# A change to a kernel

A Trainium2 kernel in raw Bass. Each change is traced through the code before it is run; then its result is given, and at the end why.

## The inputs

The reference program's inputs, by name, type and shape:

~~~text
L0_attn_x: float32 [2, 1024, 256]
L0_attn_Wq: float32 [256, 2048]
L0_attn_Wk: float32 [256, 512]
L0_attn_Wv: float32 [256, 512]
L0_attn_Wo: float32 [2048, 256]
L0_attn_head_scale: float32 [1, 16, 1, 1]
L0_ffn_gamma: float32 [256]
L0_ffn_beta: float32 [256]
L0_ffn_mu: float32 [256, 16, 128]
L0_ffn_scale: float32 [1]
L0_ffn_W1: float32 [16, 256, 64]
L0_ffn_b1: float32 [16, 64]
L0_ffn_W2: float32 [16, 64, 256]
L0_ffn_b2: float32 [16, 256]
~~~

## The kernel

This version passes the check below. Parts that the changes do not touch are left out, as marked.

~~~python
from collections import Counter
from contextlib import ExitStack
import concourse.bass as bass
import numpy as np
from concourse import mybir
F32 = mybir.dt.float32
F32R = mybir.dt.float32r
BF16 = mybir.dt.bfloat16
ALU = mybir.AluOpType
ACT = mybir.ActivationFunctionType
AX_X = mybir.AxisListType.X
P = 128
BANK = 512
# ... lines 14 to 16 left out
PARTS = ((0, 0), (0, 1), (1, 0))
def plan_attention(sequences, heads, groups):
    plan, deferred, later = [], [], []
# ... lines 20 to 22 left out
    def settle():
        plan.extend(deferred)
        deferred[:] = later
        later.clear()
    def weights(who, n):
        plan.append((f"load_q{n % 2}" if who == "q" else f"load_{who}", n))
        if who == "k":
            plan.append(("scale_k", n))
        plan.extend([("weights_hi", who, n), ("weights_lo", who, n)])
    def out_weights(H):
        plan.extend([(kind, H) for kind in ("load_o", "scale_out", "out_hi", "out_lo")])
    def rope(who, n):
        plan.append(("project", who, n))
        deferred.extend([(kind, who, n) for kind in ("take", "swap", "times_cos", "times_sin", "rope_add")])
    def split_rope(who, n):
        plan.extend([("rope_hi", who, n), ("rope_lo", who, n)])
    def top(H, i):
        plan.extend([("scores", H, i), ("max", H, i)])
        deferred.append(("exp", H, i))
    def weigh(H, w, p):
        plan.append(("weigh", H, w, p))
        if p == w:
            deferred.extend([("invert", H, w), ("mixed_hi", H, w), ("mixed_lo", H, w)])
    def output(H, w):
# ... lines 47 to 70 stand in the diff
            i = H - 4
            if n == 0:
                plan.extend([("mu_squares", i), ("mu_fold", i)])
            if n == 3:
                plan.extend([("mu_sums", i), ("mu_taken", i)])
        if H == 12 and n == 0:
            plan.append(("mu_norms",))
        if H == 12 and n == 3:
            plan.append(("mu_inv",))
# ... lines 80 to 102 left out
        if 7 <= r < 7 + pairs:
            j = r - 7
            if n == 0:
                plan.append(("row_unit", j))
            if n == 3:
                plan.extend([("turn_unit", j), ("unit_hi", j), ("unit_lo", j)])
    for step, (H, w, p) in enumerate(flow):
        n = step % len(tiles)
# ... lines 111 to 127 stand in the diff
            for i in {4: (0, 1), 5: (2,), 6: (3,), 7: (4,), 8: (5,)}.get(n, ()):
                top(H + 1, i)
        if n == 5 and group_ahead:
            if place == 1:
                rope("k", G + 1)
            if place == 2:
# ... lines 134 to 140 stand in the diff
            split_rope("k", G + 1)
        if H == 1 and n in (7, 9) and sequences > 1:
            turn_x(1, (n - 7) // 2)
        if step >= 2:
            weigh(*flow[step - 2])
        if n == 3 and H:
            output(H - 1, 3)
# ... lines 148 to 159 left out
def attend(shared, gamma_d, beta_d, row_scale_d, nc, y_sb, slot_vectors, mu_loaded, mu_d, x_d, wq_d, wk_d, wv_d, wo_d, head_scale_d, cos_d, sin_d, ident_d, hidden_d):
    B, N, D = x_d.shape
    DH = P
    HEADS = wq_d.shape[1] // DH
    GROUPS = wk_d.shape[1] // DH
    SHARE = HEADS // GROUPS
    TILES = N // P
    KT = D // P
    SCALE = DH ** -0.5
    PAIR = 2 * P
    assert TILES == 8 and KT == 2 and B == 2 and HEADS == 16
    E, S = mu_d.shape[1:]
    plan = plan_attention(B, HEADS, GROUPS)
    kinds, at = {}, {}
    for item in plan:
        at[item] = kinds.get(item[0], 0)
        kinds[item[0]] = at[item] + 1
    def count(kind, *which):
# ... lines 178 to 184 stand in the diff
    for item in plan:
        if item[0] == "scores" or item[0] in BANKS:
            n = banks_of(item)
            place = (place + n - 1) // n * n % 4
# ... lines 189 to 199 left out
    with ExitStack() as ctx:
        def sb(name, shape, dt=F32):
            return ctx.enter_context(nc.sbuf_tensor(name, shape, dt))
        def psum(name, shape, dt=F32):
            return ctx.enter_context(nc.psum_tensor(name, shape, dt))
        def sem(name):
            return ctx.enter_context(nc.semaphore(name))
        xT = (shared["xT"], sb("xT_1", [P, 2, KT, N], F32R))
        rows, units, ident, gamma, beta = (
            shared[name] for name in ("rows", "units", "ident", "gamma", "beta"))
        norms, inv_mu, ffn_scale = (shared[name] for name in ("norms", "inv_mu", "scale"))
# ... lines 211 to 219 stand in the diff
        rotated = sb("rotated", [P, N])
        cos_part = sb("cos_part", [P, 2, N])
        raw_k = sb("raw_k", [P, KT, DH])
        raw_v = sb("raw_v", [P, KT, DH])
        raw_q = sb("raw_q", [P, 2, KT, DH])
        raw_o = sb("raw_o", [P, D])
        wk_sb = sb("wk_sb", [P, 2, KT, DH], F32R)
# ... lines 227 to 235 stand in the diff
        row_sum = sb("row_sum", [P, 2, TILES])
        inv_sum = sb("inv_sum", [P, 2, TILES])
        bn = sb("bn", [P, 2, 6])
        mean_var = sb("mean_var", [P, TILES, 2])
# ... lines 240 to 246 left out
        row_factor = sb("row_factor", [P, TILES])
        ring = psum("ring", [P, 4 * BANK])
        turned = psum("turned", [P, 2, BANK])
# ... lines 250 to 257 stand in the diff
                engine.wait_ge(done[kind], count(kind, *which))
        def ring_cols(item, start, width):
            lo = ring_at[item] * BANK + start
            return ring[:, lo:lo + width]
        def sequence(who, n):
            return n // (HEADS if who == "q" else GROUPS)
        def columns(who, n):
            first = n % (HEADS if who == "q" else GROUPS) * DH
# ... lines 266 to 274 left out
        x_rows = x_d.rearrange("b (t p) d -> b p t d", p=P)
        wq_cols = wq_d.rearrange("(t c) n -> c t n", c=P)
        wk_cols = wk_d.rearrange("(t c) n -> c t n", c=P)
        wv_cols = wv_d.rearrange("(t c) n -> c t n", c=P)
        wo_rows = wo_d.rearrange("(h d) n -> d h n", d=DH)
# ... lines 280 to 289 stand in the diff
                    sp.dma_start(raw_k[:, :, :], wk_cols[:, :, columns("k", n)]).then_inc(done[kind], 16)
                if kind == "load_v":
                    (n,) = which
                    wait_stage(sp, "weights_lo", "v", n - 1)
                    sp.dma_start(raw_v[:, :, :], wv_cols[:, :, columns("v", n)]).then_inc(done[kind], 16)
                if kind in ("load_q0", "load_q1"):
                    (n,) = which
                    wait_stage(sp, "weights_lo", "q", n - 2)
                    sp.dma_start(raw_q[:, n % 2], wq_cols[:, :, columns("q", n)]).then_inc(done[kind], 16)
                if kind == "swap":
# ... lines 300 to 305 stand in the diff
                    (H,) = which
                    wait_stage(sp, "out_lo", H - 1)
                    sp.dma_start(raw_o[:, :], wo_rows[:, H % HEADS, :]).then_inc(done[kind], 16)
                if kind == "turn_exps" and tuple(which) == (2, 0, 0):
                    sp.dma_start(slot_vectors[:, :, :], mu_d.rearrange("(c p) e s -> p c (e s)", p=P)).then_inc(mu_loaded, 16)
                    sp.dma_start(gamma[:, :], gamma_d.rearrange("(a d) -> a d", a=1).broadcast_to([P, D])).then_inc(row_consts_loaded, 16)
                    sp.dma_start(beta[:, :], beta_d.rearrange("(a d) -> a d", a=1).broadcast_to([P, D])).then_inc(row_consts_loaded, 16)
# ... lines 313 to 327 stand in the diff
                        pe.wait_ge(done["add_output"], count("add_output", *which))
                    if kind == "mu_sums":
                        pe.wait_ge(done["mu_taken"], count("mu_taken", *which))
                    if kind == "turn_unit":
                        pe.wait_ge(done["unit_lo"], count("unit_lo", *which))
            for item in plan:
                kind, *which = item
                if kind == "mu_sums":
                    (i,) = which
                    pe.wait_ge(done["mu_fold"], i + 1)
                    pe.wait_ge(unit_ready, 2)
# ... lines 339 to 342 left out
                if kind == "turn_unit":
# ... lines 344 to 346 left out
                    for t in range(2):
                        for c in range(KT):
                            last = nc.tensor.transpose(ring_cols(item, (2 * c + t) * P, P), units[:, t, c * P:(c + 1) * P], ident[:, :])
                    last.then_inc(done[kind], 1)
                if kind == "turn_x":
                    b, c = which
                    pe.wait_ge(x_loaded[b], 16)
                    free_ring(item)
# ... lines 355 to 360 stand in the diff
                    b = sequence(who, n)
                    pe.wait_ge(done["weights_lo"], count("weights_lo", who, n))
                    pe.wait_ge(done["xT_lo"], count("xT_lo", b, KT - 1))
                    free_ring(item)
                    passes = [(c, a, m) for c in range(KT) for a, m in PARTS]
                    for half in range(N // BANK):
                        for k, (c, a, m) in enumerate(passes):
                            last = nc.tensor.matmul(ring_cols(item, half * BANK, BANK), w[:, a, c, :],
# ... lines 369 to 371 left out
                if kind == "turn_v":
                    (G,) = which
                    pe.wait_ge(done["take"], count("take", "v", G))
                    free_ring(item)
                    for t in range(TILES):
                        last = nc.tensor.transpose(ring_cols(item, t * P, P), taken[:, t * P:(t + 1) * P], ident[:, :])
                    last.then_inc(done[kind], 1)
# ... lines 379 to 405 stand in the diff
                    for k, (i, j) in enumerate(blocks):
                        last = nc.tensor.transpose(bank[:, k * P:(k + 1) * P], exps[w][:, i, j * P:(j + 1) * P], ident[:, :])
                    last.then_inc(done[kind], 1)
# ... lines 409 to 429 stand in the diff
                    window = window_at[H, w]
                    pe.wait_ge(done["mixed_lo"], window + 1)
                    pe.wait_ge(done["out_lo"], count("out_lo", H))
                    free_ring(item)
                    for t in range(2):
                        for k, (a, m) in enumerate(PARTS):
                            last = nc.tensor.matmul(ring_cols(item, t * D, D), mixed[:, window % 2, a, t * P:(t + 1) * P],
                                                    wo_sb[:, H % 2, m, :], start=k == 0, stop=k == 2)
# ... lines 438 to 447 stand in the diff
                    act.wait_ge(mu_loaded, 16)
                    if i:
                        act.wait_ge(done["mu_sums"], i)
# ... lines 451 to 460 left out
                if kind == "row_centre":
                    (j,) = which
                    act.wait_ge(done["row_inv_2"], 1)
                    for t in (2 * j, 2 * j + 1):
                        last = nc.scalar.activation(rows[:, t, :], row_of(t), ACT.Identity, bias=row_off_12[:, t:t + 1],
                                                    scale=row_inv_12[:, t:t + 1])
                    last.then_inc(done[kind], 1)
                if kind == "row_normal":
                    (j,) = which
                    act.wait_ge(done["row_centre"], j + 1)
                    for t in (2 * j, 2 * j + 1):
                        nc.scalar.activation(row_of(t), row_of(t), ACT.Identity, bias=row_off_1[:, t:t + 1],
                                             scale=row_inv_1[:, t:t + 1]).then_inc(normal_done, 1)
                if kind == "row_squares":
# ... lines 475 to 478 left out
                    for t in range(2):
                        last = nc.scalar.activation(units[:, t, :], rows[:, 2 * j + t, :], ACT.Square,
                                                    accum_out=row_sq[:, 2 * j + t:2 * j + t + 1])
# ... lines 482 to 485 left out
                if kind == "row_unit":
                    (j,) = which
                    act.wait_ge(done["row_scale"], 1)
                    if j:
                        act.wait_ge(done["turn_unit"], j)
# ... lines 491 to 493 left out
                if kind == "unit_hi":
                    (j,) = which
                    act.wait_ge(done["turn_unit"], j + 1)
                    act.wait_ge(done["project"], max(count(*item) for item in plan if item[0] == "project" and not sequence(*item[1:])))
# ... lines 498 to 500 left out
                if kind == "xT_hi":
                    b, c = which
                    act.wait_ge(done["turn_x"], count("turn_x", b, c))
                    nc.scalar.activation(xT[b][:, 0, c, :], ring_cols(("turn_x", b, c), 0, N), ACT.Copy).then_inc(done[kind], 1)
                if kind == "take":
                    who, n = which
                    act.wait_ge(done["project"], count("project", who, n))
                    earlier = takes.index((who, n)) - 1
                    if earlier >= 0:
                        if takes[earlier][0] == "v":
                            act.wait_ge(done["turn_v"], count("turn_v", takes[earlier][1]))
                        else:
# ... lines 513 to 523 stand in the diff
                    act.wait_ge(done["rope_add"], count("rope_add", who, n))
                    wait_stage(act, "scores", SHARE * (n - 1) - 1 if who == "k" else n - QUERIES, TILES - 1)
                    nc.scalar.activation(dst[:, 0, :], cos_part[:, ropes.index((who, n)) % 2, :], ACT.Copy).then_inc(done[kind], 1)
                if kind == "exp":
                    H, i = which
                    w = i // 2
                    act.wait_ge(done["max"], count("max", H, i))
# ... lines 531 to 545 stand in the diff
                    act.wait_ge(done["weigh"], count("weigh", H, w, w))
                    if window >= 2:
                        act.wait_ge(done["output"], window - 1)
# ... lines 549 to 557 stand in the diff
                steps[0] += 1
            def settle():
                dve.wait_ge(dve_step, steps[0])
            def variances():
                return mean_var[:, :, 1:2].rearrange("p t a -> p (t a)")
            for kind, *which in plan:
                if kind == "mu_taken":
                    (i,) = which
                    dve.wait_ge(done["mu_sums"], i + 1)
                    nc.vector.tensor_copy(norms[:, 2 * i:2 * i + 2], ring_cols(("mu_sums", i), 0, 2)).then_inc(done[kind], 1)
# ... lines 568 to 572 left out
                if kind == "row_stats":
                    (t,) = which
                    dve.wait_ge(done["add_output"], count("add_output", HEADS - 1, 3))
# ... lines 576 to 578 left out
                if kind == "row_vary":
                    settle()
                    nc.vector.tensor_scalar(row_std[:, :], variances(), LN_EPS, None, ALU.add).then_inc(done[kind], 1)
                if kind == "row_inv_1":
# ... lines 583 to 589 left out
                    nc.vector.tensor_scalar(row_std[:, :], row_inv_2[:, :], LN_EPS, None, ALU.add).then_inc(done[kind], 1)
                if kind == "row_inv_2":
# ... lines 592 to 598 left out
                    nc.vector.tensor_tensor(row_off_12[:, :], row_off_1[:, :], row_inv_2[:, :], ALU.mult).then_inc(done[kind], 1)
                if kind == "row_scale":
# ... lines 601 to 606 left out
                    nc.vector.tensor_scalar(row_factor[:, :], row_factor[:, :], ffn_scale[:, 0:1], None, ALU.mult).then_inc(done[kind], 1)
                if kind == "unit_lo":
                    (j,) = which
                    dve.wait_ge(done["unit_hi"], j + 1)
                    cols = slice(2 * j * P, 2 * (j + 1) * P)
                    nc.vector.tensor_tensor(xT[0][:, 1, :, cols], ring_cols(("turn_unit", j), 0, BANK).rearrange("p (c n) -> p c n", c=KT),
                                            xT[0][:, 0, :, cols].bitcast(F32), ALU.subtract).then_inc(done[kind], 1)
                if kind == "xT_lo":
                    b, c = which
# ... lines 616 to 638 stand in the diff
                    wait_stage(dve, "add_output", H - 2, w)
                    nc.vector.reciprocal(inv_sum[:, H % 2, 2 * w:2 * w + 2], row_sum[:, H % 2, 2 * w:2 * w + 2]).then_inc(done[kind], 1)
                if kind == "mixed_lo":
                    H, w = which
                    window = window_at[H, w]
                    dve.wait_ge(done["mixed_hi"], window + 1)
                    nc.vector.tensor_tensor(mixed[:, window % 2, 1, :], mix[:, window % 2, 0:PAIR],
                                            mixed[:, window % 2, 0, :].bitcast(F32), ALU.subtract).then_inc(done[kind], 1)
                if kind == "add_output":
                    H, w = which
                    dve.wait_ge(done["output"], count("output", H, w))
# ... lines 650 to 654 left out
                        last = nc.vector.scalar_tensor_tensor(y_row, ring_cols(("output", H, w), t * D, D), inv_sum[:, H % 2, i:i + 1],
                                                              y_row, ALU.mult, ALU.add)
                    last.then_inc(done[kind], 1)
        @block.gpsimd
        def _(pool):
            nc.gpsimd.memset(unit[:, 0:1], 1.0).then_inc(unit_ready, 1)
            nc.gpsimd.memset(unit[:, 1:2], SCALE).then_inc(unit_ready, 1)
            pool.wait_ge(unit_ready, 2)
            one, score_scale = unit[:, 0:1], unit[:, 1:2]
            for kind, *which in plan:
                if kind == "mu_fold":
                    (i,) = which
                    pool.wait_ge(done["mu_squares"], i + 1)
                    nc.gpsimd.tensor_tensor(units[:, 0, :], units[:, 0, :], units[:, 1, :], ALU.add).then_inc(done[kind], 1)
# ... lines 669 to 676 left out
                if kind == "scale_k":
                    (n,) = which
                    pool.wait_ge(done["load_k"], 16 * count("load_k", n))
                    nc.gpsimd.tensor_tensor(raw_k[:, :, :], raw_k[:, :, :], column(score_scale, raw_k), ALU.mult).then_inc(done[kind], 1)
                if kind in ("weights_hi", "weights_lo"):
                    who, n = which
                    source = {"q": raw_q[:, n % 2], "k": raw_k[:, :, :], "v": raw_v[:, :, :]}[who]
                    w = {"q": wq_sb[:, n % 2], "k": wk_sb, "v": wv_sb}[who]
                if kind == "weights_hi":
                    if who == "k":
                        pool.wait_ge(done["scale_k"], count("scale_k", n))
                    elif who == "v":
# ... lines 689 to 695 stand in the diff
                    nc.gpsimd.tensor_tensor(w[:, 1], source, w[:, 0].bitcast(F32), ALU.subtract).then_inc(done[kind], 1)
# ... lines 697 to 703 stand in the diff
                    (H,) = which
                    pool.wait_ge(done["scale_out"], count("scale_out", H))
                    wait_stage(pool, "output", H - 2, 3)
                    nc.gpsimd.tensor_tensor(wo_sb[:, H % 2, 0], raw_o[:, :], one.broadcast_to([P, D]), ALU.mult).then_inc(done[kind], 1)
                if kind == "out_lo":
                    (H,) = which
                    pool.wait_ge(done["out_hi"], count("out_hi", H))
                    nc.gpsimd.tensor_tensor(wo_sb[:, H % 2, 1], raw_o[:, :], wo_sb[:, H % 2, 0].bitcast(F32), ALU.subtract
                                            ).then_inc(done[kind], 1)
                if kind in ("times_cos", "times_sin", "rope_add", "rope_lo"):
                    who, n = which
                    order = ropes.index((who, n))
# ... lines 716 to 724 stand in the diff
                    nc.gpsimd.tensor_tensor(rotated[:, :], rotated[:, :], sin_sb[:, :], ALU.mult).then_inc(done[kind], 1)
                if kind == "rope_add":
                    pool.wait_ge(done["times_cos"], count("times_cos", who, n))
                    pool.wait_ge(done["times_sin"], count("times_sin", who, n))
                    nc.gpsimd.tensor_tensor(part, part, rotated[:, :], ALU.add).then_inc(done[kind], 1)
                if kind == "rope_lo":
                    dst = kT[:, n % 2] if who == "k" else qT[:, n % QUERIES]
                    pool.wait_ge(done["rope_hi"], count("rope_hi", who, n))
                    nc.gpsimd.tensor_tensor(dst[:, 1, :], part, dst[:, 0, :].bitcast(F32), ALU.subtract).then_inc(done[kind], 1)
def plan_experts(sequences, experts, tiles):
    plan = []
# ... lines 736 to 743 left out
    def output(v, pair):
# ... lines 745 to 751 left out
    def weigh(v, k):
# ... lines 753 to 837 left out
def soft_experts(nc, y_sb, raw_mu, mu_loaded, gamma_d, beta_d, mu_d, scale_d, w1_d, b1_d, w2_d, b2_d, ident_d, out_d):
    B, N, D = out_d.shape
    _, E, S = mu_d.shape
# ... lines 841 to 848 left out
def experts(nc, shared, y_sb, raw_mu, mu_loaded, mu_d, w1_d, b1_d, w2_d, b2_d, out_d):
    B, N, D = out_d.shape
    _, E, S = mu_d.shape
    H = w1_d.shape[2]
    TILES = N // P
    KT = D // P
    ES = E * S
    UNIT = 4
# ... lines 857 to 860 left out
    plan = plan_experts(B, E, TILES)
    kinds, at = {}, {}
    for item in plan:
        at[item] = kinds.get(item[0], 0)
        kinds[item[0]] = at[item] + 1
    def count(kind, *which):
        return at[(kind, *which)] + 1
# ... lines 868 to 873 left out
    with ExitStack() as ctx:
        def sb(name, shape, dt=F32):
            return ctx.enter_context(nc.sbuf_tensor(f"ffn_{name}", shape, dt))
        def psum(name, shape, dt=F32):
            return ctx.enter_context(nc.psum_tensor(f"ffn_{name}", shape, dt))
        def sem(name):
            return ctx.enter_context(nc.semaphore(f"ffn_{name}"))
        mu = sb("mu", [P, 2, KT, ES], F32R)
        ident, gamma, beta, scale, inv_mu = (shared[name] for name in ("ident", "gamma", "beta", "scale", "inv_mu"))
# ... lines 883 to 886 left out
        weights = sb("weights", [P, 2, UNIT, N], F32R)
# ... lines 888 to 892 left out
        hidden = sb("hidden_h", [P, UNIT, S])
# ... lines 894 to 911 left out
        neg_max = sb("neg_max2", [P, 2])
# ... lines 913 to 918 left out
        turned = psum("turned2", [P, 2, BANK])
        small = psum("small", [P, 2, BANK])
        spread_ps = psum("spread", [P, 2, BANK])
        done = {kind: sem(f"{kind}_done") for kind in kinds}
        consts_loaded, w1_loaded, w2_loaded, bias_ones_ready, slot_ones_ready = (
            sem("consts2_loaded"), sem("w1_loaded"), sem("w2_loaded"), sem("bias_ones_ready"), sem("slot_ones_ready"))
        dve_step, stored, normal_done = sem("dve_step2"), sem("stored"), sem("later_normal_done")
# ... lines 926 to 943 left out
        def _(sp):
            sp.dma_start(b1_sb[:, :], b1_d.rearrange("e h -> h e"), allow_slow_non_contiguous=True).then_inc(consts_loaded, 16)
            def load_weights(v):
                e = v % PER * UNIT
                if v:
                    sp.wait_ge(done["hidden"], v)
                for c in range(KT):
                    sp.dma_start(w1_sb[:, c], w1_d[e:e + UNIT, c * P:(c + 1) * P, :].rearrange("e p h -> p e h")).then_inc(w1_loaded, 16)
# ... lines 952 to 968 left out
        def _(pe):
            passes = [(c, a, m) for c in range(KT) for a, m in PARTS]
# ... lines 971 to 982 left out
            def free_turned(item):
                n = turned_at[item]
                if n >= 2:
# ... lines 986 to 992 left out
                    if kind == "wide":
                        first, half = which
                        widened = "widened_b" if half else "widened_a"
                        pe.wait_ge(done[widened], first + 1)
            for item in plan:
# ... lines 998 to 1024 left out
                if kind == "turn":
                    g, half = which
# ... lines 1027 to 1070 left out
                if kind == "peaks":
                    v, half = which
# ... lines 1073 to 1078 left out
                if kind == "wide":
                    v, half = which
# ... lines 1081 to 1103 left out
        def _(act):
            for item in plan:
# ... lines 1106 to 1118 left out
                if kind == "centre":
                    b, j = which
                    act.wait_ge(done["offsets"], 1)
                    for t in (2 * j, 2 * j + 1):
                        nc.scalar.activation(rows[b][:, t, :], flat(y_row(b, t)), ACT.Identity, bias=offset_12[:, b, t:t + 1],
                                             scale=inv_12[:, b, t:t + 1]).then_inc(done[kind], 1)
                    for t in (2 * j, 2 * j + 1):
                        if t == 2 * j:
                            act.wait_ge(done[kind], 2 * count(kind, *which))
                        nc.scalar.activation(flat(y_row(b, t)), flat(y_row(b, t)), ACT.Identity, bias=offset_1[:, b, t:t + 1],
                                             scale=inv_1[:, b, t:t + 1]).then_inc(normal_done, 1)
                if kind == "later_unit":
# ... lines 1131 to 1134 left out
                    for t in range(2):
                        last = nc.scalar.activation(units_at(b, j)[:, t, :], rows_at(b, j)[:, t, :], ACT.Copy,
                                                    scale=row_scale[:, b, 2 * j + t:2 * j + t + 1])
                    last.then_inc(done[kind], 1)
                if kind == "squares":
# ... lines 1140 to 1143 left out
                    for t in range(2):
                        last = nc.scalar.activation(units_at(b, j)[:, t, :], rows_at(b, j)[:, t, :], ACT.Square,
                                                    accum_out=squared[:, b, 2 * j + t:2 * j + t + 1])
# ... lines 1147 to 1158 left out
                if kind == "exp":
# ... lines 1160 to 1165 left out
                    nc.scalar.activation(exps[:, :], ring[:, :], ACT.Exp, bias=neg_max[:, g % 2:g % 2 + 1],
                                         scale=inv_mu[:, g % E:g % E + 1], accum_out=total[:, g % 2:g % 2 + 1]).then_inc(done[kind], 1)
# ... lines 1168 to 1178 left out
                if kind == "gelu":
# ... lines 1180 to 1184 left out
                    for k in range(UNIT):
                        e = v % PER * UNIT + k
                        last = nc.scalar.activation(hidden[0:H, k, :], small_at_item(("hidden", v))[0:H, k * S:(k + 1) * S], ACT.Gelu,
                                                    bias=b1_sb[:, e:e + 1])
# ... lines 1189 to 1210 left out
        def _(dve):
            steps = [0]
            def step(instruction):
                instruction.then_inc(dve_step, 1)
                steps[0] += 1
            def settle():
                dve.wait_ge(dve_step, steps[0])
# ... lines 1218 to 1226 left out
            for item in plan:
# ... lines 1228 to 1269 left out
                if kind == "unit_lo":
                    b, j = which
                    dve.wait_ge(done["unit_hi"], count("unit_hi", b, j))
                    cols = slice(j * 2 * P, (j + 1) * 2 * P)
                    nc.vector.tensor_tensor(rowsT[:, 1, :, cols], turned_at_item(("turn_unit", b, j)).rearrange("p (c n) -> p c n", c=KT),
                                            rowsT[:, 0, :, cols].bitcast(F32), ALU.subtract).then_inc(done[kind], 1)
# ... lines 1276 to 1295 left out
                if kind == "turned":
                    g, half = which
# ... lines 1298 to 1329 left out
                    nc.vector.tensor_tensor(slots[:, 1, ks, 0:D], small_at_item(("output", v, pair)).rearrange("p (k d) -> p k d", k=2),
                                            slots[:, 0, ks, 0:D].bitcast(F32), ALU.subtract).then_inc(done[kind], 1)
                if kind == "peak":
                    v, half = which
# ... lines 1334 to 1394 left out
                if kind == "normal_3":
                    b, half = which
# ... lines 1397 to 1444 left out
def program(nc, x, wq, wk, wv, wo, head_scale, gamma, beta, mu, scale, w1, b1, w2, b2, cos, sin, ident, hidden, out):
    B, N, D = x.shape
    with (nc.sbuf_tensor("y_sb", [P, B * N // P, D], F32) as y_sb,
          nc.sbuf_tensor("exps_and_mu", [P, D // P, mu.shape[1] * mu.shape[2]], F32) as exps, nc.semaphore("mu_loaded") as mu_loaded):
        attention(nc, y_sb, exps, mu_loaded, mu, x, wq, wk, wv, wo, head_scale, cos, sin, ident, hidden)
        soft_experts(nc, y_sb, exps, mu_loaded, gamma, beta, mu, scale, w1, b1, w2, b2, ident, out)
def kernel(**inputs):
# ... lines 1452 to 1457 left out
    for name in _INS:
        a = _np.ascontiguousarray(inputs[name])
        arrays[f"in_{name}_dram"] = a
        args.append(nc.dram_tensor(f"in_{name}_dram", a.shape, _mybir.dt.from_np(a.dtype), kind="ExternalInput").ap())
    for name, a in constants(1024, 128).items():
        arrays[f"{name}_dram"] = a
        args.append(nc.dram_tensor(f"{name}_dram", a.shape, _mybir.dt.from_np(a.dtype), kind="ExternalInput").ap())
    for i, (shape, dtype) in enumerate(_OUTS):
        dt = _mybir.dt.from_np(_np.dtype(dtype))
        args.append(nc.dram_tensor(f"out_{i}_dram", shape, dt, kind="ExternalOutput").ap())
# ... lines 1468 to 1471 left out
~~~

## The check

Each version is built for the chip and then run in the instruction-level simulator with its race detector on. The run must end, and the outputs must be finite and agree with the reference within bounds. A version can fail by a data race, a semaphore race, a deadlock, NaN or inf, wrong values, a read of memory that it has not written, or a refusal by the build. The simulator fills memory that was never written with NaN and refuses most reads of bytes that still belong to an earlier tile.

## Change 1, to the kernel above

~~~diff
--- before.py
+++ after.py
@@ -47,24 +47,32 @@
         plan.extend([("output", H, w), ("add_output", H, w)])
     def turn_x(b, c):
         plan.extend([("turn_x", b, c), ("xT_hi", b, c), ("xT_lo", b, c)])
-    for who, n in (("v", 0), ("k", 0), ("q", 0), ("q", 1)):
-        weights(who, n)
+    weights("k", 0)
+    weights("q", 0)
+    plan.append(("load_tables",))
+    weights("v", 0)
+    weights("q", 1)
     turn_x(0, 0)
     turn_x(0, 1)
-    for who in ("k", "q"):
-        rope(who, 0)
-        settle()
-    plan.extend([("project", "v", 0), ("take", "v", 0), ("turn_v", 0), ("v_hi", 0), ("v_lo", 0)])
-    split_rope("k", 0)
-    split_rope("q", 0)
+    def pieces(half):
+        for who in ("k", "q"):
+            plan.extend([(kind, who, half) for kind in ("near", "far", "join", "part_hi")])
+        plan.extend([("part_lo", who, half) for who in ("k", "q")])
+    plan.extend([("first", "k", 0), ("first", "q", 0), ("project", "v", 0), ("first", "k", 1), ("first", "q", 1)])
+    pieces(0)
+    plan.append(("take", "v", 0))
+    for i in range(2):
+        plan.extend([("scores", 0, i), ("max", 0, i), ("exp", 0, i)])
+    pieces(1)
+    plan.append(("turn_v", 0))
     rope("q", 1)
+    plan.extend([("v_copy", 0)])
+    weights("q", 2)
+    out_weights(0)
     settle()
-    out_weights(0)
-    for i in range(6):
+    for i in range(2, 6):
         top(0, i)
         settle()
-    split_rope("q", 1)
-    weights("q", 2)
     def early(H, n):
         pairs, first = 4, heads
         if 4 <= H < 12:
@@ -111,17 +119,21 @@
         following, ahead = H + 1 < total, H + 2 < total
         G, place = H // share, H % share
         group_ahead = G + 1 < sequences * groups
-        if n == 0:
+        if n == (0 if H else 4):
             if H + 3 < total:
                 weights("q", H + 3)
             if group_ahead and place in (0, 1):
                 weights("kv"[place], G + 1)
         if n == 4 and following:
             out_weights(H + 1)
-        plan.extend([("turn_exps", H, w, p), ("exps_hi", H, w, p), ("exps_lo", H, w, p)])
+        if H == 0 and n == 2 and sequences > 1:
+            plan.append(("load_x", 1))
+        plan.extend([("turn_exps", H, w, p), ("copy_a" if step % 2 == 0 else "copy_b", H, w, p)])
         settle()
         if n in (0, 2):
             top(H, 6 + n // 2)
+        if H == 0 and n == 1:
+            split_rope("q", 1)
         if n == 1 and ahead:
             rope("q", H + 2)
         if following:
@@ -134,7 +146,7 @@
                 plan.append(("project", "v", G + 1))
                 deferred.append(("take", "v", G + 1))
         if n == 9 and group_ahead and place == 2:
-            plan.extend([("turn_v", G + 1), ("v_hi", G + 1), ("v_lo", G + 1)])
+            plan.extend([("turn_v", G + 1), ("v_copy", G + 1)])
         if n == 7 and ahead:
             split_rope("q", H + 2)
         if n == 1 and group_ahead and place == 2:
@@ -178,7 +190,7 @@
         return at[(kind, *which)] + 1
     HELD = 3
     QUERIES = 2
-    BANKS = {"turn_x": 2, "mu_sums": 1, "turn_unit": 1, "project": 2, "turn_v": 2, "output": 1}
+    BANKS = {"turn_x": 2, "mu_sums": 1, "turn_unit": 1, "first": 1, "project": 2, "turn_v": 2, "output": 1}
     def banks_of(item):
         return (2 if item[2] >= 4 else 1) if item[0] == "scores" else BANKS[item[0]]
     ring_at, ring_before, held, place = {}, {}, {}, 0
@@ -211,9 +223,9 @@
         qT = sb("qT", [P, QUERIES, 2, N], F32R)
         kT = sb("kT", [P, 2, 2, N], F32R)
         taken = sb("taken", [P, N])
-        v_sb = sb("v_sb", [P, 2, 2, N], F32R)
+        v_sb = sb("v_sb", [P, 2, N])
         exps = [sb(f"exps{w}", [P, 2, (w + 1) * PAIR]) for w in range(4)]
-        exp_parts = sb("exp_parts", [P, HELD, 2, BANK], F32R)
+        exps_turned = sb("exps_turned", [P, HELD, BANK])
         mixed = sb("mixed", [P, 2, 2, PAIR], F32R)
         cos_sb = sb("cos_sb", [P, N])
         sin_sb = sb("sin_sb", [P, N])
@@ -227,9 +239,7 @@
         wv_sb = sb("wv_sb", [P, 2, KT, DH], F32R)
         wq_sb = sb("wq_sb", [P, 2, 2, KT, DH], F32R)
         wo_sb = sb("wo_sb", [P, 2, 2, D], F32R)
-        ident_b = sb("ident_b", [P, P], BF16)
-        hidden = sb("hidden", [P, P])
-        hidden_b = sb("hidden_b", [P, P], BF16)
+        hidden = sb("hidden", [P, N])
         head_scale = sb("head_scale", [P, HEADS])
         unit = sb("unit", [P, 2])
         neg_max = sb("neg_max", [P, 2, TILES])
@@ -250,8 +260,8 @@
         mix = psum("mix", [P, 2, BANK])
         done = {kind: sem(f"{kind}_done") for kind in kinds}
         row_consts_loaded, dve_step, normal_done = sem("row_consts_loaded"), sem("dve_step"), sem("normalised")
-        consts_loaded, tables_loaded, consts_ready, unit_ready = (
-            sem("consts_loaded"), sem("tables_loaded"), sem("consts_ready"), sem("unit_ready"))
+        ident_loaded, hidden_loaded, consts_ready, unit_ready, head_scale_loaded = (
+            sem("ident_loaded"), sem("hidden_loaded"), sem("consts_ready"), sem("unit_ready"), sem("head_scale_loaded"))
         x_loaded = [sem(f"x{b}_loaded") for b in range(B)]
         def wait_stage(engine, kind, *which):
             if (kind, *which) in at:
@@ -280,10 +290,15 @@
         block = ctx.enter_context(nc.Block())
         @block.sync
         def _(sp):
+            sp.dma_start(ident[:, :], ident_d).then_inc(ident_loaded, 16)
             sp.dma_start(y_sb[:, 0:TILES, :], x_rows[0]).then_inc(x_loaded[0], 16)
-            sp.dma_start(ident[:, :], ident_d).then_inc(consts_loaded, 16)
-            sp.dma_start(hidden[:, :], hidden_d).then_inc(consts_loaded, 16)
             for kind, *which in plan:
+                if kind == "load_tables":
+                    sp.dma_start(cos_sb[:, :], cos_d).then_inc(done[kind], 16)
+                    sp.dma_start(sin_sb[:, :], sin_d).then_inc(done[kind], 16)
+                if kind == "load_x":
+                    (b,) = which
+                    sp.dma_start(y_sb[:, b * TILES:(b + 1) * TILES, :], x_rows[b]).then_inc(x_loaded[b], 16)
                 if kind == "load_k":
                     (n,) = which
                     wait_stage(sp, "weights_lo", "k", n - 1)
@@ -300,6 +315,8 @@
                     sp.wait_ge(done["take"], count("take", *which))
                     if count(kind, *which) > 1:
                         sp.wait_ge(done["rope_add"], count(kind, *which) - 1)
+                    else:
+                        sp.wait_ge(done["join"], 4)
                     sp.dma_start(rotated[0:64, :], taken[64:128, :]).then_inc(done[kind], 16)
                     sp.dma_start(rotated[64:128, :], taken[0:64, :]).then_inc(done[kind], 16)
                 if kind == "load_o":
@@ -313,15 +330,17 @@
                     sp.dma_start(ffn_scale[:, :], row_scale_d.rearrange("(a d) -> a d", a=1).broadcast_to([P, 1])).then_inc(row_consts_loaded, 16)
         @block.tensor
         def _(pe):
-            pe.wait_ge(consts_ready, 2)
+            pe.wait_ge(ident_loaded, 16)
             def free_ring(item):
                 for kind, *which in ring_before[item]:
                     if kind == "turn_x":
                         pe.wait_ge(done["xT_lo"], count("xT_lo", *which))
+                    if kind == "first":
+                        pe.wait_ge(done["far"], count("far", *which))
                     if kind == "project":
                         pe.wait_ge(done["take"], count("take", *which))
                     if kind == "turn_v":
-                        pe.wait_ge(done["v_lo"], count("v_lo", *which))
+                        pe.wait_ge(done["v_copy"], count("v_copy", *which))
                     if kind == "scores":
                         pe.wait_ge(done["exp"], count("exp", *which))
                     if kind == "output":
@@ -355,6 +374,17 @@
                     for t in range(TILES):
                         last = nc.tensor.transpose(ring_cols(item, t * P, P), y_sb[:, b * TILES + t, c * P:(c + 1) * P], ident[:, :])
                     last.then_inc(done[kind], 1)
+                if kind == "first":
+                    who, half = which
+                    w = wk_sb if who == "k" else wq_sb[:, 0]
+                    pe.wait_ge(done["weights_lo"], count("weights_lo", who, 0))
+                    pe.wait_ge(done["xT_lo"], count("xT_lo", 0, KT - 1))
+                    free_ring(item)
+                    passes = [(c, a, m) for c in range(KT) for a, m in PARTS]
+                    for k, (c, a, m) in enumerate(passes):
+                        last = nc.tensor.matmul(ring_cols(item, 0, BANK), w[:, a, c, :], xT[0][:, m, c, half * BANK:(half + 1) * BANK],
+                                                start=k == 0, stop=k == len(passes) - 1)
+                    last.then_inc(done[kind], 1)
                 if kind == "project":
                     who, n = which
                     w = {"q": wq_sb[:, n % 2], "k": wk_sb, "v": wv_sb}[who]
@@ -379,27 +409,26 @@
                 if kind == "scores":
                     H, i = which
                     G = H // SHARE
-                    if i == 0:
+                    if H == 0:
+                        pe.wait_ge(done["part_lo"], count("part_lo", "q", i // 4))
+                    elif i == 0:
                         pe.wait_ge(done["rope_lo"], count("rope_lo", "q", H))
-                        pe.wait_ge(done["rope_lo"], count("rope_lo", "k", G))
+                        if G:
+                            pe.wait_ge(done["rope_lo"], count("rope_lo", "k", G))
                     free_ring(item)
                     width = (i + 1) * P
                     for lo in range(0, width, BANK):
                         hi = min(width, lo + BANK)
-                        diagonal = hi == width
                         for k, (a, m) in enumerate(PARTS):
                             last = nc.tensor.matmul(ring_cols(item, lo, hi - lo), qT[:, H % QUERIES, a, i * P:(i + 1) * P],
-                                                    kT[:, G % 2, m, lo:hi], start=k == 0, stop=k == 2 and not diagonal)
-                        if diagonal:
-                            last = nc.tensor.matmul(ring_cols(item, width - P, P), ident_b[:, :], hidden_b[:, :],
-                                                    start=False, stop=True)
+                                                    kT[:, G % 2, m, lo:hi], start=k == 0, stop=k == 2)
                     last.then_inc(done[kind], 1)
                 if kind == "turn_exps":
                     H, w, p = which
                     n = flow_at[tuple(which)]
                     pe.wait_ge(done["exp"], count("exp", H, 2 * w + 1))
                     if n >= 2:
-                        pe.wait_ge(done["exps_lo"], n - 1)
+                        pe.wait_ge(done["copy_b" if n % 2 else "copy_a"], n // 2)
                     bank = turned[:, n % 2, :]
                     j = 2 * p
                     blocks = [(0, j), (1, j), (1, j + 1)] if p == w else [(0, j), (1, j), (0, j + 1), (1, j + 1)]
@@ -409,21 +438,19 @@
                 if kind == "weigh":
                     H, w, p = which
                     n, G, window = flow_at[tuple(which)], H // SHARE, window_at[H, w]
-                    pe.wait_ge(done["exps_lo"], n + 1)
+                    pe.wait_ge(done["copy_b" if n % 2 else "copy_a"], n // 2 + 1)
                     if p == 0:
                         if window >= 2:
                             pe.wait_ge(done["mixed_lo"], window - 1)
                         if w == 0:
-                            pe.wait_ge(done["v_lo"], count("v_lo", G))
-                    parts = exp_parts[:, n % HELD]
+                            pe.wait_ge(done["v_copy"], count("v_copy", G))
                     for half in range(2):
                         j = 2 * p + half
                         alone = p == w and half == 1
                         out = mix[:, window % 2, P:PAIR] if alone else mix[:, window % 2, 0:PAIR]
                         cols = slice(PAIR, 3 * P) if alone else slice(half * PAIR, (half + 1) * PAIR)
-                        for k, (a, m) in enumerate(PARTS):
-                            last = nc.tensor.matmul(out, v_sb[:, G % 2, a, j * P:(j + 1) * P], parts[:, m, cols],
-                                                    start=j == 0 and k == 0, stop=alone and k == 2)
+                        last = nc.tensor.matmul(out, v_sb[:, G % 2, j * P:(j + 1) * P], exps_turned[:, n % HELD, cols],
+                                                start=j == 0, stop=alone)
                     last.then_inc(done[kind], 1)
                 if kind == "output":
                     H, w = which
@@ -438,10 +465,9 @@
                     last.then_inc(done[kind], 1)
         @block.scalar
         def _(act):
-            act.dma_start(cos_sb[:, :], cos_d).then_inc(tables_loaded, 16)
-            act.dma_start(sin_sb[:, :], sin_d).then_inc(tables_loaded, 16)
-            act.dma_start(head_scale[:, :], head_scale_d.rearrange("a h b c -> (a b c) h").broadcast_to([P, HEADS])).then_inc(tables_loaded, 16)
-            act.dma_start(y_sb[:, TILES:2 * TILES, :], x_rows[1]).then_inc(x_loaded[1], 16)
+            act.dma_start(hidden[:, N - P:N], hidden_d).then_inc(hidden_loaded, 16)
+            act.dma_start(head_scale[:, :], head_scale_d.rearrange("a h b c -> (a b c) h").broadcast_to([P, HEADS])
+                          ).then_inc(head_scale_loaded, 16)
             for kind, *which in plan:
                 if kind == "mu_squares":
                     (i,) = which
@@ -513,11 +539,17 @@
                             act.wait_ge(done["times_cos"], count("times_cos", *takes[earlier]))
                             act.wait_ge(done["swap"], 32 * count("swap", *takes[earlier]))
                     nc.scalar.activation(taken[:, :], ring_cols(("project", who, n), 0, N), ACT.Copy).then_inc(done[kind], 1)
-                if kind == "v_hi":
+                if kind == "v_copy":
                     (G,) = which
                     act.wait_ge(done["turn_v"], count("turn_v", G))
                     wait_stage(act, "weigh", SHARE * (G - 1) - 1, 3, 3)
-                    nc.scalar.activation(v_sb[:, G % 2, 0, :], ring_cols(("turn_v", G), 0, N), ACT.Copy).then_inc(done[kind], 1)
+                    nc.scalar.activation(v_sb[:, G % 2, :], ring_cols(("turn_v", G), 0, N), ACT.Copy).then_inc(done[kind], 1)
+                if kind == "part_hi":
+                    who, half = which
+                    dst = kT if who == "k" else qT
+                    cols = slice(half * BANK, (half + 1) * BANK)
+                    act.wait_ge(done["join"], count("join", *which))
+                    nc.scalar.activation(dst[:, 0, 0, cols], cos_part[:, "kq".index(who), cols], ACT.Copy).then_inc(done[kind], 1)
                 if kind == "rope_hi":
                     who, n = which
                     dst = kT[:, n % 2] if who == "k" else qT[:, n % QUERIES]
@@ -531,15 +563,15 @@
                     wait_stage(act, "turn_exps", H - 1, w, w)
                     wait_stage(act, "invert", H - 2, w)
                     nc.scalar.activation(exps[w][:, i % 2, 0:(i + 1) * P], ring_cols(("scores", H, i), 0, (i + 1) * P), ACT.Exp,
-                                         bias=neg_max[:, H % 2, i:i + 1], accum_out=row_sum[:, H % 2, i:i + 1]
+                                         bias=neg_max[:, H % 2, i:i + 1], scale=-1.0, accum_out=row_sum[:, H % 2, i:i + 1]
                                          ).then_inc(done[kind], 1)
-                if kind == "exps_hi":
+                if kind == "copy_a":
                     H, w, p = which
                     n, width = flow_at[tuple(which)], width_of(w, p)
                     act.wait_ge(done["turn_exps"], n + 1)
                     if n >= HELD:
                         act.wait_ge(done["weigh"], n - HELD + 1)
-                    nc.scalar.activation(exp_parts[:, n % HELD, 0, 0:width], turned[:, n % 2, 0:width], ACT.Copy).then_inc(done[kind], 1)
+                    nc.scalar.activation(exps_turned[:, n % HELD, 0:width], turned[:, n % 2, 0:width], ACT.Copy).then_inc(done[kind], 1)
                 if kind == "mixed_hi":
                     H, w = which
                     window = window_at[H, w]
@@ -549,9 +581,9 @@
                     nc.scalar.activation(mixed[:, window % 2, 0, :], mix[:, window % 2, 0:PAIR], ACT.Copy).then_inc(done[kind], 1)
         @block.vector
         def _(dve):
-            dve.wait_ge(consts_loaded, 2 * 16)
-            nc.vector.tensor_copy(ident_b[:, :], ident[:, :]).then_inc(consts_ready, 1)
-            nc.vector.tensor_copy(hidden_b[:, :], hidden[:, :]).then_inc(consts_ready, 1)
+            dve.wait_ge(hidden_loaded, 16)
+            nc.vector.memset(hidden[:, 0:N - P], 0.0).then_inc(consts_ready, 1)
+            dve.wait_ge(consts_ready, 1)
             steps = [0]
             def step(instruction):
                 instruction.then_inc(dve_step, 1)
@@ -616,23 +648,43 @@
                     dve.wait_ge(done["xT_hi"], count("xT_hi", b, c))
                     nc.vector.tensor_tensor(xT[b][:, 1, c, :], ring_cols(("turn_x", b, c), 0, N),
                                             xT[b][:, 0, c, :].bitcast(F32), ALU.subtract).then_inc(done[kind], 1)
-                if kind == "v_lo":
-                    (G,) = which
-                    dve.wait_ge(done["v_hi"], count("v_hi", G))
-                    nc.vector.tensor_tensor(v_sb[:, G % 2, 1, :], ring_cols(("turn_v", G), 0, N),
-                                            v_sb[:, G % 2, 0, :].bitcast(F32), ALU.subtract).then_inc(done[kind], 1)
+                if kind in ("near", "far", "join", "part_lo"):
+                    who, half = which
+                    cols = slice(half * BANK, (half + 1) * BANK)
+                    part = cos_part[:, "kq".index(who), cols]
+                if kind == "near":
+                    dve.wait_ge(done["first"], count("first", *which))
+                    dve.wait_ge(done["load_tables"], 2 * 16)
+                    nc.vector.tensor_tensor(part, ring_cols(("first", who, half), 0, BANK), cos_sb[:, cols], ALU.mult).then_inc(done[kind], 1)
+                if kind == "far":
+                    if count(kind, *which) > 1:
+                        dve.wait_ge(done["join"], count(kind, *which) - 1)
+                    far = ring_cols(("first", who, half), 0, BANK)
+                    nc.vector.tensor_tensor(rotated[0:64, cols], far[64:128], sin_sb[64:128, cols], ALU.mult)
+                    nc.vector.tensor_tensor(rotated[64:128, cols], far[0:64], sin_sb[0:64, cols], ALU.mult).then_inc(done[kind], 1)
+                if kind == "join":
+                    dve.wait_ge(done["near"], count("near", *which))
+                    dve.wait_ge(done["far"], count("far", *which))
+                    nc.vector.tensor_tensor(part, part, rotated[:, cols], ALU.subtract).then_inc(done[kind], 1)
+                if kind == "part_lo":
+                    dst = kT if who == "k" else qT
+                    dve.wait_ge(done["part_hi"], count("part_hi", *which))
+                    nc.vector.tensor_tensor(dst[:, 0, 1, cols], part, dst[:, 0, 0, cols].bitcast(F32), ALU.subtract).then_inc(done[kind], 1)
                 if kind == "max":
                     H, i = which
                     dve.wait_ge(done["scores"], count("scores", H, i))
                     wait_stage(dve, "exp", H - 2, i)
-                    nc.vector.tensor_reduce(neg_max[:, H % 2, i:i + 1], ring_cols(("scores", H, i), 0, (i + 1) * P),
-                                            AX_X, ALU.max, negate=True).then_inc(done[kind], 1)
-                if kind == "exps_lo":
+                    width = (i + 1) * P
+                    tile = ring_cols(("scores", H, i), 0, width)
+                    nc.vector.tensor_tensor_reduce(tile, tile, hidden[:, N - width:N], -1.0, 3.0e38, ALU.add, ALU.min,
+                                                   neg_max[:, H % 2, i:i + 1]).then_inc(done[kind], 1)
+                if kind == "copy_b":
                     H, w, p = which
                     n, width = flow_at[tuple(which)], width_of(w, p)
-                    dve.wait_ge(done["exps_hi"], n + 1)
-                    nc.vector.tensor_tensor(exp_parts[:, n % HELD, 1, 0:width], turned[:, n % 2, 0:width],
-                                            exp_parts[:, n % HELD, 0, 0:width].bitcast(F32), ALU.subtract).then_inc(done[kind], 1)
+                    dve.wait_ge(done["turn_exps"], n + 1)
+                    if n >= HELD:
+                        dve.wait_ge(done["weigh"], n - HELD + 1)
+                    nc.vector.tensor_copy(exps_turned[:, n % HELD, 0:width], turned[:, n % 2, 0:width]).then_inc(done[kind], 1)
                 if kind == "invert":
                     H, w = which
                     dve.wait_ge(done["exp"], count("exp", H, 2 * w + 1))
@@ -689,7 +741,10 @@
                         pool.wait_ge(done["load_v"], 16 * count("load_v", n))
                     else:
                         pool.wait_ge(done[f"load_q{n % 2}"], 16 * count(f"load_q{n % 2}", n))
-                    wait_stage(pool, "project", who, n - 2 if who == "q" else n - 1)
+                    if (who, n) in (("k", 1), ("q", 2)):
+                        pool.wait_ge(done["first"], 4)
+                    else:
+                        wait_stage(pool, "project", who, n - 2 if who == "q" else n - 1)
                     nc.gpsimd.tensor_tensor(w[:, 0], source, column(one, source), ALU.mult).then_inc(done[kind], 1)
                 if kind == "weights_lo":
                     pool.wait_ge(done["weights_hi"], count("weights_hi", who, n))
@@ -697,7 +752,7 @@
                 if kind == "scale_out":
                     (H,) = which
                     pool.wait_ge(done["load_o"], 16 * count("load_o", H))
-                    pool.wait_ge(tables_loaded, 3 * 16)
+                    pool.wait_ge(head_scale_loaded, 16)
                     nc.gpsimd.tensor_tensor(raw_o[:, :], raw_o[:, :], head_scale[:, H % HEADS:H % HEADS + 1].broadcast_to([P, D]),
                                             ALU.mult).then_inc(done[kind], 1)
                 if kind == "out_hi":
@@ -716,9 +771,11 @@
                     part = cos_part[:, order % 2, :]
                 if kind == "times_cos":
                     pool.wait_ge(done["take"], count("take", who, n))
-                    pool.wait_ge(tables_loaded, 3 * 16)
+                    pool.wait_ge(done["load_tables"], 2 * 16)
                     if order >= 2:
                         pool.wait_ge(done["rope_lo"], count("rope_lo", *ropes[order - 2]))
+                    else:
+                        pool.wait_ge(done["part_lo"], 4)
                     nc.gpsimd.tensor_tensor(part, taken[:, :], cos_sb[:, :], ALU.mult).then_inc(done[kind], 1)
                 if kind == "times_sin":
                     pool.wait_ge(done["swap"], 32 * count("swap", who, n))
~~~

### Trace

1. Hunks in order.
- Plan: weights reordered; `load_tables` added; k0 and q0 go through `first`, `near`, `far`, `join`, `part_hi`, `part_lo` by halves of 512; `split_rope("q", 1)` and the `("q", 3)` weights move into head 0; `load_x` added; `exps_hi`/`exps_lo` become alternating `copy_a`/`copy_b`; `v_hi`/`v_lo` become `v_copy`.
- Ring: `first` takes 1 bank.
- Buffers: `v_sb` and `exps_turned` are single fp32 copies; `hidden` becomes [P, N]; bf16 copies go.
- Semaphores: `ident_loaded`, `hidden_loaded`, `head_scale_loaded` replace the shared ones.
- SP: new loads; the first swap waits on `join`. PE: `first`, score waits, no mask matmul, one fp32 matmul per `weigh` half.
- ACT: `part_hi`, `v_copy`, `copy_a`, exp with `scale=-1.0`. DVE: memset, four rope stages, `tensor_tensor_reduce`, `copy_b`. Pool: waits on `first`, `load_tables`, `part_lo`.

2. Ring start. `turn_x` takes banks 0-1 and 2-3; `first` k0 takes 0, q0 takes 1; project v0 takes 2-3; `first` k1 takes 0, q1 takes 1; scores (0,0) and (0,1) take 2 and 3; `turn_v` 0-1; project q1 2-3; scores (0,2), (0,3) take 0, 1; (0,4) takes 2-3. The code that fills `ring_before` is left out; free_ring has branches for each predecessor kind. `first` k1 waits `far` k0. `near` k0 also reads bank 0, but it stands before `far` on DVE, whose queue the Trainium skill's PSUM page calls strict FIFO, and `far` signals last. The bank is free then.

3. Does the start deadlock? PE: `first` k0, q0, project v0 (needs `weights_lo` v0 and `xT_lo`), `first` k1 (needs `far` k0), `first` q1 (`far` q0). DVE reaches `far` k0 after `first` count 1 and 32 on `load_tables`. ACT's `part_hi` follows `join`; then `take` v0 frees banks 2-3 for scores (0,0). DVE does max (0,0), (0,1) before `near` k1; ACT does both exps before `part_hi` k1. `turn_v` waits `far` q1; project q1 waits exp (0,1); `take` q1 waits `turn_v`. Pool does weights q2 (`first` >= 4) and out weights before `times_cos` q1. SP has load_q0 for n=2 waiting only on `weights_lo` q0, then load_o, then swap. Apart from those of `first` k1 and q1 on `far` k0 and q0, which need only `first` k0 and q0 from PE, every edge here points backward in the plan.

4. Counts of the rope pieces. `first` order k0, q0, k1, q1 equals the `near` order, so values 1 to 4 match. `part_lo`: k0=1, q0=2, k1=3, q1=4. Scores (0,0..3) wait 2 and read columns below 512; (0,4) waits 4. `part_lo` itself waits `part_hi`, so the hi half is covered too. For H=1..3, `if G` skips the k wait, and PE has already passed 4 in program order.

5. Are `far` and `join` right? `rotated[0:64]` = upper rows times `sin_sb[64:128]`; `rotated[64:128]` = lower rows times `sin_sb[0:64]`; then `part - rotated`. The old path multiplied swapped rows by `sin_sb` at the destination and added. These agree if the two halves of `sin_sb` are opposite in sign, as a table built for the old swap-and-add would be; the table's construction is left out. Each `far` instruction reads one PSUM and one SBUF operand at the same start partition 64 or 0, so the Vector page's two-SBUF-input hang does not apply. Output on another quadrant only makes an instruction held in that page's model. The first `far` carries no increment; the second, behind it in the FIFO, does. `join` waits `far` by semaphore, which the no-wait read-after-write warning demands.

6. Reuse of `rotated` and `cos_part`. q0's `far` waits join 1, k1's waits join 2, q1's waits join 3. The first swap DMA waits `join` 4. `times_cos` for q1 (order 0) and q2 (order 1), if `ropes` is plan-derived as its uses suggest, waits `part_lo` 4, after which neither `part_hi` nor `part_lo` still reads the slots. Closed by `pool.wait_ge(done["part_lo"], 4)`.

7. Weights. (k,1) overwrites `wk_sb`, (q,2) overwrites `wq_sb[:, 0]`; both were read by `first`, four in all, and both wait 4. (q,3) waits project q1, (k,2) waits project k1, both in the plan. Project q2 at H=0, n=1 follows weights q2. Project q3 at H=1 follows weights q3 at H=0, n=4.

8. The mask. `tensor_tensor_reduce(tile, tile, hidden[:, N - width:N], -1.0, 3.0e38, ALU.add, ALU.min, ...)`. Read as (scores + hidden) times -1 with a min from 3e38, the result is -max, and exp(-tile + neg_max) = exp(scores + hidden - max). The mask sign then matches the old added matmul. For i=0 the slice is 896:1024, the loaded block; for i=7 it is 0:1024 with zeros first and the block on the diagonal. Were the -1.0 applied to `tile` alone, the sign of `hidden` would need to flip; the instruction's text and the constant are not printed. The writer's deliberate pairing of -1.0, min and `scale=-1.0` fits the first reading.

9. Is that instruction legal? One PSUM input, one SBUF input, fp32 output in PSUM: the PSUM page allows each. DVE waits `hidden_loaded` 16 and `consts_ready` 1 before anything, so all 1024 columns are written. ACT's exp waits `max`, and the ring waits `exp`, so the in-place write is enclosed. The next scores matmul uses start=True, so stale contents cannot leak in.

10. Copies. Step n=2: turn_exps waits `copy_a` 1 (step 0). n=3: `copy_b` 1 (step 1). n=10: `copy_a` 5 (step 8). `weigh` n waits n//2+1: n=0 gives 1, n=1 gives `copy_b` 1, n=7 gives 4. Copies with n >= 3 wait `weigh` n-2, that is step n-3, planned one step earlier; no cycle. Widths 384 and 512 are the only columns read. DVE and ACT are on opposite `turned` banks by parity.

11. `weigh` matmuls. Both operands are fp32, N=256 or 128. start is true only at j=0, covering 256 columns; the `alone` matmul accumulates on 128:256. `v_sb[G % 2]` is rewritten after weigh of the last head of group G-2.

12. Does q1 arrive before its scores? `split_rope("q", 1)` is planned at n=1 of head 0; `top(1, ...)` comes from n=4 and waits `rope_lo` q1. `qT[:, 1]` has no earlier reader.

13. Loads. `load_tables` has two DMAs and is awaited only at 32. `ident`, `hidden`, `head_scale` each own a semaphore. `load_x` at H=0, n=2 precedes `turn_x(1, ...)` at H=1, which waits `x_loaded[1]` 16; later adds to that half follow. Other uses of removed names could sit only in left-out, unchanged lines. SBUF shrinks: 8 KiB and 6 KiB saved, 3.5 KiB added.

14. Weighing. No race or cycle remains in the printed lines. What stays open is the sign reading of step 8 and the table of step 5, both consistent with the code's own pairing. The riskiest new access is the first swap DMA and `times_cos` reusing `rotated` and `cos_part`, closed by `sp.wait_ge(done["join"], 4)` and `pool.wait_ge(done["part_lo"], 4)`. The forecast is that the version passes.

Verdict before the run: it passes the check (chance of passing: 80 in 100).

### Result

The version passed the check. It also gave the right result on a Trainium2 chip.

## Why change 1 passed

A near version failed with a data race:

~~~text
RaceCondition: Single-core race (core 0)
READ(qT) without proper synchronization with prior op WRITE(qT) which is DVE instruction #27, but this READ is only synchronized with DVE instructions through #25.
Prior Instruction I-9243 : DVE TensorTensor wait:S[part_hi_done]>=4 out=[dt.float32r@qT_set+1536:[[4096, 128], [1, 512]]] in=[dt.float32@cos_part_set+1536:[[2048, 128], [1, 512]], dt.float32@qT_set+512:[[4096, 128], [1, 512]]] op=AluOpType.subtract  update:S[part_lo_done]++1
[cut]
~~~

From that version to this one:

~~~diff
--- before.py
+++ after.py
@@ -411,6 +411,5 @@
                     G = H // SHARE
                     if H == 0:
-                        if i == 0:
-                                                    pe.wait_ge(done["part_lo"], count("part_lo", "q", i // 4))
+                        pe.wait_ge(done["part_lo"], count("part_lo", "q", i // 4))
                     elif i == 0:
                         pe.wait_ge(done["rope_lo"], count("rope_lo", "q", H))
~~~

The easiest place to break was head 0's scores, because q0 and k0 now arrive in two halves of 512 columns. Scores (0,0) to (0,3) read columns below 512. Scores (0,4) and (0,5) read `qT` columns from 512 up and `kT` past 512. The `part_lo` order k0, q0, k1, q1 gives values 1 to 4. `pe.wait_ge(done["part_lo"], count("part_lo", "q", i // 4))` therefore asks for 2 up to i=3 and 4 from i=4.

The near version kept this wait under `if i == 0:`, so PE never asked for 4 there. Its message names the pair's writer: I-9243 writes `qT_set+1536`, 512 elements, after `part_hi_done` >= 4. Offset 1536 is slot 0, part 1, column 512, which is q's second `part_lo`.

The reader was synchronized only through DVE #25, two instructions short. By plan order #25 is likely q1's `join`, reached through ACT's `part_hi` and then `take` of q1, which frees the ring for (0,4). The reading instruction is not printed; it is likely the (0,4) matmul.

The rule comes from the code and the message: a wait that the reading engine has passed must cover another engine's last write of the columns read, by that write's own increment, by that of a later compute instruction of that engine, or through an engine that had itself waited for one of these, as `part_lo` waits for `part_hi`. The near version on a chip: not run.

The trace in hindsight. Step 4 decided it: counts 1 to 4, with (0,4) waiting 4, are exactly what the near version lost, although step 14 ranked the reuse of `rotated` and `cos_part` as riskier. Step 1 has one slip: the ("q", 3) weights do not move into head 0, because the old `if n == 0:` already planned them there at n=0, and the change only delays them to n=4. Step 5 rested on a sine table that is left out, step 8 on an assumed reading of `tensor_tensor_reduce`, and "For H=1..3" in step 4 on a `SHARE` of 4, which follows from the input shapes. The right values, in the simulator and on the chip, settle the sine signs and the mask sign.

To carry over. When a producer is split into halves, check that every consumer's wait rises at the first index that reads the second half; a wait made only for the first tile covers only the first half.
